# Conditioned multi-head attention layer, residual, then causal depthwise convolution, in fp32

A Trainium2 kernel in Tile, and a series of changes to it. Each change is traced through the code, then its result is given.

The kernel first builds per-channel gains and shifts from `cond`, then walks 64 units, each one batch, one pair of heads and one half of the queries. A unit computes eight score tiles on PE into the two-slot PSUM tag "s", copies them to SBUF tiles of tag "sp", takes the maximum over keys, and applies subtract, `Exp` and a running sum on Vector, Scalar and GpSimd. `values()` and `finish()` of a unit run during the next unit (those of the last unit after the loop) and write one normalised `oT` tile, which eight `Out` products later read. PE keeps the order of the code, and the lists returned by `cut` place projections, transposes, output products and stores between a unit's steps. Tags with fixed slot counts and the dependences between tiles order everything else.

## The reference

~~~python
import numpy as np
import jax
import jax.numpy as jnp
def _softmax(x, axis=-1):
    return jax.nn.softmax(x, axis=axis)
def _gelu(x):
    return jax.nn.gelu(x, approximate=True)
def _silu(x):
    return jax.nn.silu(x)
def _sigmoid(x):
    return jax.nn.sigmoid(x)
def _layernorm(x, axis=-1, eps=1e-05):
    m = jnp.mean(x, axis=axis, keepdims=True)
    v = jnp.var(x, axis=axis, keepdims=True)
    return (x - m) / jnp.sqrt(v + eps)
def _scatter_add(tgt, idx, src, axis=0):
    return tgt.at[idx].add(src)
def _segment_sum(src, seg, n):
    return jax.ops.segment_sum(src, seg, n)
kernel_name = 'mk_cond_resid_d2_seqx_r2_08221c'
def setup_inputs(seed: int=0):
    np.random.seed(seed)
    _w = jnp.asarray
    def _rec_inputs():
        import jax
        import jax.numpy as jnp
        _rk = jax.random.key(seed)
        x = -0.0003929 + 0.9999 * jax.random.normal(jax.random.fold_in(_rk, 1), (4, 1024, 1024), jnp.float32)
        _lenS = 1024 - jax.random.randint(jax.random.fold_in(_rk, 7), (4,), 0, max(1, 1024 // 4) + 1, jnp.int32)
        _lenS2 = 1024 - jax.random.randint(jax.random.fold_in(_rk, 8), (4,), 0, max(1, 1024 // 4) + 1, jnp.int32)
        cond_2048 = 0.00782532 + 1.00527 * jax.random.normal(jax.random.fold_in(_rk, 11), (4, 1024), jnp.float32)
        return (x, cond_2048)
    x, cond_2048 = _rec_inputs()
    def _L0_cond_setup():
        import jax, jax.numpy as jnp
        import numpy as np
        HEADS = 16
        EPS = 1e-06
        def _rms_norm(x, g):
            xf = x.astype(jnp.float32)
            y = xf * jax.lax.rsqrt(jnp.mean(xf * xf, axis=-1, keepdims=True) + EPS)
            return y.astype(x.dtype) * g
        key = jax.random.key(seed)
        ks = jax.random.split(key, 6)
        b, n, dim, emb_dim = (4, 1024, 1024, 1024)
        d_head = dim // HEADS
        return {'x': jax.random.normal(ks[0], (b, n, dim), jnp.float32), 'emb': jax.random.normal(ks[1], (b, 1, emb_dim), jnp.float32), 'W_emb': jax.random.normal(ks[2], (emb_dim, 2 * dim), jnp.float32) * emb_dim ** (-0.5), 'b_emb': jnp.zeros((2 * dim,), jnp.float32), 'g_norm': jnp.ones((dim,), jnp.float32), 'W_qkv': jax.random.normal(ks[3], (dim, 3 * dim), jnp.float32) * dim ** (-0.5), 'g_q': jnp.ones((d_head,), jnp.float32), 'g_k': jnp.ones((d_head,), jnp.float32), 'W_out': jax.random.normal(ks[4], (dim, dim), jnp.float32) * dim ** (-0.5)}
    _L0_cond_all = _L0_cond_setup()
    _L0_cond_in = {k: v for k, v in _L0_cond_all.items() if k in ('W_emb', 'b_emb', 'g_norm', 'W_qkv', 'g_q', 'g_k', 'W_out')}
    del _L0_cond_all
    def _L1_cond_setup():
        import jax, jax.numpy as jnp
        import numpy as np
        key = jax.random.key(seed)
        k1, k2, k3 = jax.random.split(key, 3)
        B, L, D, K = (4, 2048, 1024, 4)
        x = jax.random.normal(k1, (B, L, D), dtype=jnp.float32)
        w = jax.random.normal(k2, (K, 1, D), dtype=jnp.float32) * 0.1
        b = jax.random.normal(k3, (D,), dtype=jnp.float32) * 0.1
        return {'x': x, 'w': w, 'b': b}
    _L1_cond_all = _L1_cond_setup()
    _L1_cond_in = {k: v for k, v in _L1_cond_all.items() if k in ('b',)}
    del _L1_cond_all
    return {'x': x, 'cond_2048': cond_2048, 'L0_cond_W_emb': _L0_cond_in['W_emb'], 'L0_cond_b_emb': _L0_cond_in['b_emb'], 'L0_cond_g_norm': _L0_cond_in['g_norm'], 'L0_cond_W_qkv': _L0_cond_in['W_qkv'], 'L0_cond_g_q': _L0_cond_in['g_q'], 'L0_cond_g_k': _L0_cond_in['g_k'], 'L0_cond_W_out': _L0_cond_in['W_out'], 'L1_cond_b': _L1_cond_in['b']}
def reference(x, cond_2048, L0_cond_W_emb, L0_cond_b_emb, L0_cond_g_norm, L0_cond_W_qkv, L0_cond_g_q, L0_cond_g_k, L0_cond_W_out, L1_cond_b):
    import jax
    import jax.numpy as jnp
    def _L0_cond_ref(x, emb, W_emb, b_emb, g_norm, W_qkv, g_q, g_k, W_out):
        import jax, jax.numpy as jnp
        import numpy as np
        HEADS = 16
        EPS = 1e-06
        def _rms_norm(x, g):
            xf = x.astype(jnp.float32)
            y = xf * jax.lax.rsqrt(jnp.mean(xf * xf, axis=-1, keepdims=True) + EPS)
            return y.astype(x.dtype) * g
        b, n, dim = x.shape
        h = HEADS
        d = dim // h
        scale_shift = emb @ W_emb + b_emb
        scale, shift = jnp.split(scale_shift, 2, axis=-1)
        xn = _rms_norm(x, g_norm) * (1.0 + scale) + shift
        qkv = xn @ W_qkv
        qkv = qkv.reshape(b, n, 3, h, d)
        q, k, v = jnp.moveaxis(qkv, 2, 0)
        q = jnp.swapaxes(q, 1, 2)
        k = jnp.swapaxes(k, 1, 2)
        v = jnp.swapaxes(v, 1, 2)
        q = _rms_norm(q, g_q)
        k = _rms_norm(k, g_k)
        logits = jnp.einsum('bhqd,bhkd->bhqk', q, k) * d ** (-0.5)
        attn = jax.nn.softmax(logits, axis=-1)
        o = jnp.einsum('bhqk,bhkd->bhqd', attn, v)
        o = jnp.swapaxes(o, 1, 2).reshape(b, n, dim)
        return o + o @ W_out
    def _L1_cond_ref(x, w, b):
        import jax, jax.numpy as jnp
        import numpy as np
        K = w.shape[0]
        D = x.shape[-1]
        y = jax.lax.conv_general_dilated(x, w, window_strides=(1,), padding=[(K - 1, 0)], feature_group_count=D, dimension_numbers=('NWC', 'WIO', 'NWC'))
        return y + b
    x = x + _L0_cond_ref(x, cond_2048[:, None, :], L0_cond_W_emb, L0_cond_b_emb, L0_cond_g_norm, L0_cond_W_qkv, L0_cond_g_q, L0_cond_g_k, L0_cond_W_out)
    x = x + _L1_cond_ref(x, cond_2048[:, None, :], L1_cond_b)
    return x
_drawn_inputs = setup_inputs
def setup_inputs(seed=0):
    import zlib
    import numpy as np
    out = dict(_drawn_inputs(seed))
    spreads = {'L0_cond_b_emb': (0.0, 0.1),
     'L0_cond_g_norm': (1.0, 0.578),
     'L0_cond_g_q': (1.0, 0.6),
     'L0_cond_g_k': (1.0, 0.6)}
    factors = {}
    for name, (base, spread) in spreads.items():
        noise = np.random.default_rng([zlib.crc32(name.encode()), seed]).standard_normal(out[name].shape)
        drawn = base * np.exp(spread * noise) if base else spread * noise
        out[name] = jnp.asarray(drawn.astype(out[name].dtype))
    for name, factor in factors.items():
        out[name] = (out[name] * factor).astype(out[name].dtype)
    return out
~~~

## The kernel

This version passes the check below.

~~~python
import math
from contextlib import ExitStack
from itertools import accumulate
import concourse.bass as bass
import concourse.tile as tile
from concourse import bass_isa, mybir
from concourse.masks import make_identity
from concourse._compat import with_exitstack
F32 = mybir.dt.float32
AF = mybir.ActivationFunctionType
ALU = mybir.AluOpType
AX = mybir.AxisListType
P = 128
HEADS = 16
EPS = 1e-06
@with_exitstack
def kernel_body(
    ctx: ExitStack,
    tc: tile.TileContext,
    x: bass.AP,
    cond: bass.AP,
    w_emb: bass.AP,
    b_emb: bass.AP,
    g_norm: bass.AP,
    w_qkv: bass.AP,
    g_q: bass.AP,
    g_k: bass.AP,
    w_out: bass.AP,
    conv_b: bass.AP,
    out: bass.AP,
):
    nc = tc.nc
    B, N, DIM = x.shape
    D = DIM // HEADS
    NJ = DIM // P
    NT = N // P
    HN = N // 2
    HT = NT // 2
    TAPS = cond.shape[0]
    PAD = TAPS - 1
    W3 = 3 * P
    KH = NJ // 2
    assert 2 * D == P and HN == 512 and B == TAPS
    const = ctx.enter_context(tc.tile_pool(name="const", bufs=1))
    wpool = ctx.enter_context(tc.tile_pool(name="wpool", bufs=1))
    apool = ctx.enter_context(tc.tile_pool(name="apool", bufs=1))
    small = ctx.enter_context(tc.tile_pool(name="small", bufs=2))
    ps_s = ctx.enter_context(tc.tile_pool(name="ps_s", bufs=2, space=bass.MemoryType.PSUM))
    ps_m = ctx.enter_context(tc.tile_pool(name="ps_m", bufs=3, space=bass.MemoryType.PSUM))
    ps_a = ctx.enter_context(tc.tile_pool(name="ps_a", bufs=1, space=bass.MemoryType.PSUM))
    ctx.enter_context(tc.manual_schedule(engines={mybir.EngineType.PE}))
    turn = [0]
    def evacuate(dst, src):
        turn[0] ^= 1
        if turn[0]:
            nc.scalar.copy(dst, src)
        else:
            nc.vector.tensor_copy(dst, src)
    ident = const.tile([P, P], F32, name="ident")
    make_identity(nc, ident)
    ones = const.tile([P, D], F32, name="ones")
    nc.vector.memset(ones, 1.0)
    R_COND, R_G, R_CB, R_BE = 0, TAPS * NJ, (TAPS + 1) * NJ, (TAPS + 2) * NJ
    R_GQ = R_BE + 2 * NJ
    NR = R_GQ + 2
    rows = apool.tile([P, HN], F32, tag="junk", name="rows", bufs=1)[:NR, :P]
    nc.sync.dma_start(rows[R_COND:R_G, :], cond.rearrange("k (j p) -> (k j) p", p=P))
    nc.sync.dma_start(rows[R_G:R_CB, :], g_norm.rearrange("(j p) -> j p", p=P))
    nc.sync.dma_start(rows[R_CB:R_BE, :], conv_b.rearrange("(j p) -> j p", p=P))
    nc.sync.dma_start(rows[R_BE:R_GQ, :], b_emb.rearrange("(j p) -> j p", p=P))
    for i, g in enumerate((g_q, g_k)):
        for h in range(2):
            nc.sync.dma_start(rows[R_GQ + i : R_GQ + i + 1, h * D : (h + 1) * D], g.rearrange("(o d) -> o d", o=1))
    cols_ps = ps_m.tile([P, 512], F32, tag="m", name="cols_ps")
    nc.tensor.transpose(cols_ps[:, :NR], rows, ident[:NR, :NR])
    cols = const.tile([P, NR], F32, name="cols")
    nc.vector.tensor_copy(cols, cols_ps[:, :NR])
    condT = apool.tile([P, HN], F32, tag="rec", name="condT", bufs=1)
    condT = condT[:, : NJ * B].rearrange("p (j b) -> p j b", b=B)
    nc.vector.tensor_copy(condT, cols[:, R_COND:R_G].rearrange("p (b j) -> p j b", j=NJ))
    gqk = const.tile([P, 1], F32, name="gqk")
    nc.vector.scalar_tensor_tensor(
        gqk,
        cols[:, R_GQ : R_GQ + 1],
        1.0 / math.sqrt(D),
        cols[:, R_GQ + 1 : R_GQ + 2],
        ALU.mult,
        ALU.mult,
    )
    tap_self = const.tile([P, NJ], F32, name="tap_self")
    nc.vector.tensor_scalar_add(tap_self, cols[:, R_COND + PAD * NJ : R_G], 1.0)
    halo = const.tile([P, NJ, PAD], F32, name="halo")
    mod_sb = []
    for g in range(2):
        mod_ps = ps_s.tile([P, 2, HN], F32, tag="s", name=f"mod_ps_{g}")
        for k in range(NJ):
            we = apool.tile([P, 2, HN], F32, tag="sp", name=f"we_{g}_{k}", bufs=9)
            nc.sync.dma_start(
                we, w_emb[k * P : (k + 1) * P, g * DIM : (g + 1) * DIM].rearrange("p (h d) -> p h d", h=2)
            )
            for h in range(2):
                nc.tensor.matmul(
                    mod_ps[:B, h, :], condT[:, k, :], we[:, h, :], start=(k == 0), stop=(k == NJ - 1)
                )
        mod_sb.append(apool.tile([P, DIM], F32, tag=("mx", "sum")[g], name=f"mod_sb_{g}", bufs=1))
        evacuate(mod_sb[g][:B, :], mod_ps[:B].rearrange("p h d -> p (h d)"))
    modT_ps = ps_m.tile([P, 512], F32, tag="m", name="modT_ps")[:, : 2 * NJ * B]
    for c in range(2 * NJ):
        nc.tensor.transpose(
            modT_ps[:, c * B : (c + 1) * B], mod_sb[c // NJ][:B, c % NJ * P : (c % NJ + 1) * P], ident[:B, :B]
        )
    mod = const.tile([P, 2 * NJ, B], F32, name="mod")
    nc.vector.tensor_add(
        mod,
        modT_ps.rearrange("p (c b) -> p c b", b=B),
        cols[:, R_BE:R_GQ].unsqueeze(2).to_broadcast([P, 2 * NJ, B]),
    )
    gain = mod[:, :NJ, :]
    nc.vector.scalar_tensor_tensor(
        gain,
        mod[:, :NJ, :],
        1.0,
        cols[:, R_G:R_CB].unsqueeze(2).to_broadcast([P, NJ, B]),
        ALU.add,
        ALU.mult,
    )
    def rsqrt_(t):
        nc.scalar.activation(t, t, AF.Sqrt)
        nc.vector.reciprocal(t, t)
    class Quarter:
        def __init__(self, b, q):
            self.b, self.q = b, q
        def load(self):
            b, q = self.b, self.q
            ss = small.tile([P, 2, 2], F32, tag="ss", name=f"ss_{b}_{q}")
            rn = small.tile([P, 2], F32, tag="rn", name=f"rn_{b}_{q}")
            self.xt = {}
            for i in range(2):
                t0 = (2 * q + i) * P
                for g in range(2):
                    xt = apool.tile([P, HN], F32, tag="xt", name=f"xt_{b}_{q}_{i}_{g}", bufs=4)
                    nc.sync.dma_start(xt, x[b, t0 : t0 + P, g * HN : (g + 1) * HN])
                    sq = apool.tile([P, HN], F32, tag="junk", name=f"xsq_{b}_{q}_{i}_{g}", bufs=1)
                    nc.scalar.activation(sq, xt, AF.Square, accum_out=ss[:, i, g : g + 1])
                    self.xt[i, g] = xt
            nc.vector.tensor_add(rn, ss[:, :, 0], ss[:, :, 1])
            nc.vector.tensor_scalar(rn, rn, 1.0 / DIM, EPS, ALU.mult, ALU.add)
            rsqrt_(rn)
            for i in range(2):
                for g in range(2):
                    nc.vector.tensor_scalar_mul(self.xt[i, g], self.xt[i, g], rn[:, i : i + 1])
        def chunks(self, g):
            b, q = self.b, self.q
            if g == 0:
                self.xnT = apool.tile([P, NJ, 2 * P], F32, tag="xnT", name=f"xnT_{b}_{q}", bufs=4)
            tp = ps_m.tile([P, 2, 2 * P], F32, tag="m", name=f"xtp_{b}_{q}_{g}")
            for jj in range(2):
                j = 2 * g + jj
                for i in range(2):
                    nc.tensor.transpose(
                        tp[:, jj, i * P : (i + 1) * P],
                        self.xt[i, j // KH][:, j % KH * P : (j % KH + 1) * P],
                        ident,
                    )
            for jj in range(2):
                j = 2 * g + jj
                dst = self.xnT[:, j, :]
                s, t = gain[:, j, b : b + 1], mod[:, NJ + j, b : b + 1]
                if jj:
                    nc.scalar.activation(dst, tp[:, jj, :], AF.Identity, bias=t, scale=s)
                else:
                    nc.vector.tensor_scalar(dst, tp[:, jj, :], s, t, ALU.mult, ALU.add)
    class Pair:
        def __init__(self, b, c):
            self.b, self.c = b, c
            self.qk = {}
        def load(self):
            b, c = self.b, self.c
            self.w = []
            for kh in range(2):
                w = wpool.tile([P, KH, W3], F32, tag="w", name=f"w_{b}_{c}_{kh}", bufs=3)
                for s in range(3):
                    col = s * DIM + c * P
                    nc.sync.dma_start(
                        w[:, :, s * P : (s + 1) * P],
                        w_qkv[kh * HN : (kh + 1) * HN, col : col + P].rearrange("(k p) d -> p k d", p=P),
                    )
                self.w.append(w)
        def begin(self):
            b, c = self.b, self.c
            self.v = apool.tile([P, NT, P], F32, tag="v", name=f"v_{b}_{c}", bufs=3)
            self.qT, self.kT = {}, {}
        def project(self, t, kh):
            b, c = self.b, self.c
            if kh == 0:
                self.pm = ps_m.tile([P, 512], F32, tag="m", name=f"pqkv_{b}_{c}_{t}")
            pm = self.pm
            for k in range(kh * KH, (kh + 1) * KH):
                nc.tensor.matmul(
                    pm[:, :W3],
                    quarters[b, t // 2].xnT[:, k, t % 2 * P : (t % 2 + 1) * P],
                    self.w[k // KH][:, k % KH, :],
                    start=(k == 0),
                    stop=(k == NJ - 1),
                )
            if kh == 0:
                return
            g = t // HT
            if t % HT == 0:
                self.qk[g] = apool.tile([P, HT, 2 * P], F32, tag="qk", name=f"qk_{b}_{c}_{g}", bufs=2)
            nc.scalar.copy(self.qk[g][:, t % HT, :], pm[:, : 2 * P])
            nc.vector.tensor_copy(self.v[:, t, :], pm[:, 2 * P : W3])
            if t % HT == HT - 1:
                self.normalize(g)
        def normalize(self, g):
            b, c = self.b, self.c
            qk = self.qk[g].rearrange("p t (h d) -> p (t h) d", d=D)
            ms = small.tile([P, 4 * HT], F32, tag="ms", name=f"ms_{b}_{c}_{g}")
            for i in range(2):
                sq = apool.tile([P, 2 * HT, D], F32, tag="x", name=f"sq_{b}_{c}_{g}_{i}", bufs=6)
                nc.scalar.activation(sq, qk[:, 2 * HT * i : 2 * HT * (i + 1), :], AF.Square)
                nc.vector.tensor_reduce(ms[:, 2 * HT * i : 2 * HT * (i + 1)], sq, AX.X, ALU.add)
            nc.vector.tensor_scalar(ms, ms, 1.0 / D, EPS, ALU.mult, ALU.add)
            rsqrt_(ms)
            nc.vector.tensor_mul(qk, qk, ms.unsqueeze(2).to_broadcast([P, 4 * HT, D]))
        def transposes(self, g, s):
            b, c = self.b, self.c
            tp = ps_m.tile([P, HN], F32, tag="m", name=f"qkt_{b}_{c}_{g}_{s}")
            for i in range(HT):
                nc.tensor.transpose(
                    tp[:, i * P : (i + 1) * P], self.qk[g][:, i, s * P : (s + 1) * P], ident
                )
            tag = ("qT", "kT")[s]
            dst = apool.tile([P, HN], F32, tag=tag, name=f"{tag}_{b}_{c}_{g}", bufs=3)
            if s:
                nc.vector.tensor_scalar_mul(dst, tp, gqk)
            else:
                nc.scalar.copy(dst, tp)
            (self.qT, self.kT)[s][g] = dst
    class Unit:
        def __init__(self, pr, half):
            self.pr, self.half = pr, half
            self.name = f"{pr.b}_{pr.c}_{half}"
            self.sp = []
        def scores(self, kts):
            pr = self.pr
            for kt in kts:
                ps = ps_s.tile([P, 2, HN], F32, tag="s", name=f"s_{self.name}_{kt}")
                for h in range(2):
                    nc.tensor.matmul(
                        ps[:, h, :],
                        pr.kT[kt // HT][h * D : (h + 1) * D, kt % HT * P : (kt % HT + 1) * P],
                        pr.qT[self.half][h * D : (h + 1) * D, :],
                        start=True,
                        stop=True,
                    )
                sp = apool.tile([P, 2, HN], F32, tag="sp", name=f"sp_{self.name}_{kt}", bufs=9)
                nc.scalar.copy(sp, ps)
                self.sp.append(sp)
                if kt == 1:
                    self.mx = apool.tile([P, 2, HN], F32, tag="mx", name=f"mx_{self.name}", bufs=1)
                if kt:
                    nc.vector.tensor_max(self.mx, self.mx if kt > 1 else self.sp[0], sp)
        def maximum(self):
            self.mb = apool.tile([P, 2, HN], F32, tag="mb", name=f"mb_{self.name}", bufs=1)
            nc.gpsimd.partition_all_reduce(
                self.mb.rearrange("p h q -> p (h q)"),
                self.mx.rearrange("p h q -> p (h q)"),
                P,
                bass_isa.ReduceOp.max,
            )
        def broadcast(self):
            mb = ps_s.tile([P, 2, HN], F32, tag="s", name=f"mbp_{self.name}")
            nc.scalar.copy(mb, self.mb)
            self.mb = mb
            self.sum = apool.tile([P, 2, HN], F32, tag="sum", name=f"sum_{self.name}", bufs=1)
        def softmax(self, kts):
            for kt in kts:
                sp = self.sp[kt]
                nc.vector.tensor_sub(sp, sp, self.mb)
                nc.scalar.activation(sp, sp, AF.Exp)
                if kt:
                    nc.gpsimd.tensor_tensor(self.sum, self.sum if kt > 1 else self.sp[0], sp, ALU.add)
        def values(self, kts):
            if kts[0] == 0:
                self.pav = ps_a.tile([P, HN], F32, tag="a", name=f"pav_{self.name}")
            for kt in kts:
                for h in range(2):
                    nc.tensor.matmul(
                        self.pav[h * D : (h + 1) * D, :],
                        self.pr.v[:, kt, h * D : (h + 1) * D],
                        self.sp[kt][:, h, :],
                        start=(kt == 0),
                        stop=(kt == NT - 1),
                    )
        def finish(self):
            b, c = self.pr.b, self.pr.c
            tot = ps_m.tile([P, HN], F32, tag="m", name=f"tot_{self.name}")
            for h in range(2):
                nc.tensor.matmul(
                    tot[h * D : (h + 1) * D, :], ones, self.sum[:, h, :], start=True, stop=True
                )
            rec = apool.tile([P, HN], F32, tag="rec", name=f"rec_{self.name}", bufs=1)
            nc.vector.reciprocal(rec, tot)
            oT = apool.tile([P, HN], F32, tag="oT", name=f"oT_{self.name}", bufs=22)
            nc.vector.tensor_mul(oT, self.pav, rec)
            oTs[b, c, self.half] = oT
    class Out:
        def __init__(self, b, j, half):
            self.b, self.j, self.half = b, j, half
            self.name = f"{b}_{j}_{half}"
        def load(self):
            b, j, half = self.b, self.j, self.half
            js = slice(j * P, (j + 1) * P)
            self.xc = apool.tile([P, HT, P], F32, tag="x", name=f"xc_{self.name}", bufs=6)
            nc.sync.dma_start(
                self.xc, x[b, half * HN : (half + 1) * HN, js].rearrange("(t p) d -> p t d", p=P)
            )
            self.w = []
            for kh in range(2):
                w = wpool.tile([P, KH, P], F32, tag="wo", name=f"wo_{self.name}_{kh}", bufs=3)
                nc.sync.dma_start(w, w_out[kh * HN : (kh + 1) * HN, js].rearrange("(k p) d -> p k d", p=P))
                self.w.append(w)
            d = self.w[j // KH][:, j % KH, :]
            nc.vector.tensor_add(d, d, ident)
        def residual(self):
            xp = ps_m.tile([P, 512], F32, tag="m", name=f"xp_{self.name}")
            for i in range(HT):
                nc.tensor.transpose(xp[:, i * P : (i + 1) * P], self.xc[:, i, :], ident)
            self.x1 = apool.tile([P, PAD + HN], F32, tag="x1", name=f"x1_{self.name}", bufs=1)
            nc.scalar.copy(self.x1[:, PAD:], xp)
        def product(self, kh):
            b, j, half, x1 = self.b, self.j, self.half, self.x1
            if kh == 0:
                self.pm = ps_m.tile([P, 512], F32, tag="m", name=f"po_{self.name}")
            for k in range(kh * KH, (kh + 1) * KH):
                nc.tensor.matmul(
                    self.pm,
                    self.w[kh][:, k % KH, :],
                    oTs[b, k, half],
                    start=(k == 0),
                    stop=(k == NJ - 1),
                )
            if kh == 0:
                return
            if half:
                nc.vector.tensor_copy(x1[:, :PAD], halo[:, j, :])
            else:
                nc.vector.memset(x1[:, :PAD], 0.0)
            nc.vector.tensor_add(x1[:, PAD:], x1[:, PAD:], self.pm)
            self.y = apool.tile([P, HN], F32, tag="x", name=f"y_{self.name}", bufs=6)
            nc.scalar.activation(
                self.y,
                x1[:, PAD:],
                AF.Identity,
                bias=cols[:, R_CB + j : R_CB + j + 1],
                scale=tap_self[:, j : j + 1],
            )
            for k in range(PAD - 1, -1, -1):
                r = R_COND + k * NJ + j
                nc.vector.scalar_tensor_tensor(
                    self.y, x1[:, k : k + HN], cols[:, r : r + 1], self.y, ALU.mult, ALU.add
                )
            if half == 0:
                nc.vector.tensor_copy(halo[:, j, :], x1[:, HN : HN + PAD])
        def store(self):
            b, j, half = self.b, self.j, self.half
            tp = ps_m.tile([P, 512], F32, tag="m", name=f"otp_{self.name}")
            for i in range(HT):
                nc.tensor.transpose(
                    tp[:, i * P : (i + 1) * P], self.y[:, i * P : (i + 1) * P], ident
                )
            ot = apool.tile([P, HT, P], F32, tag="x", name=f"ot_{self.name}", bufs=6)
            evacuate(ot.rearrange("p t d -> p (t d)"), tp)
            nc.gpsimd.dma_start(
                out[b, half * HN : (half + 1) * HN, j * P : (j + 1) * P].rearrange("(t p) d -> p t d", p=P), ot
            )
    SHARES = (0.06, 0.15, 0.06, 0.30, 0.43)
    LEAD = 3
    quarters, pairs, oTs, outs = {}, {}, {}, {}
    NB = 2 * NJ
    NTILES = B * NJ * NT
    def ahead(T):
        n, t = divmod(T, NT)
        b, c = divmod(n, NJ)
        pieces = []
        if t == 0:
            pairs[b, c] = Pair(b, c)
            pieces.append((0.0, pairs[b, c].load))
        if c == 0 and t % 2 == 0:
            quarters[b, t // 2] = Quarter(b, t // 2)
            pieces.append((0.0, quarters[b, t // 2].load))
        return pieces
    def tile(T):
        n, t = divmod(T, NT)
        b, c = divmod(n, NJ)
        pieces = []
        ends, te = divmod(T - LEAD, NT)
        if ends < 0 or te % HT != HT - 1:
            turns = {}
        else:
            pr = pairs[divmod(ends, NJ)]
            turns = {s: (0.45, lambda s=s: pr.transposes(te // HT, s)) for s in range(2)}
        if turns:
            pieces.append(turns[1])
        if T < NTILES:
            pr_ = pairs[b, c]
            if t == 0:
                pieces.append((0.0, pr_.begin))
            if c == 0 and t % 2 == 0:
                for g in range(4):
                    pieces.append((0.45, lambda g=g: quarters[b, t // 2].chunks(g)))
            pieces.append((2.6, lambda: pr_.project(t, 0)))
            if turns:
                pieces.append(turns[0])
            pieces.append((2.6, lambda: pr_.project(t, 1)))
        elif turns:
            pieces.append(turns[0])
        return pieces
    def out_load(m):
        if m < B * NB and m not in outs:
            b, i = divmod(m, NB)
            outs[m] = Out(b, i % NJ, i // NJ)
            outs[m].load()
    def out_pieces(m):
        return [
            (0.0, lambda: out_load(m)),
            (0.45, lambda: outs[m].residual()),
            (0.0, lambda: out_load(m + 1)),
            (3.5, lambda: outs[m].product(0)),
            (3.5, lambda: outs[m].product(1)),
        ]
    AHEAD = 2
    plan = [2, 1, 1, 1, 1, 1, 1, 1, 1, 1, 1, 1, 1, 1, 1, 0]
    last_plan = [2, 1, 1, 1, 1, 1, 1, 1, 1, 1, 0, 1, 0, 1, 2, 1]
    assert sum(plan) == NB and sum(last_plan) == NB and len(plan) == NB
    late = []
    def store():
        while late:
            late.pop(0)()
    def between(p):
        b, i = divmod(p, NB)
        slots = []
        for T in range(4 * p + NT + LEAD, 4 * p + NT + LEAD + 4):
            slots.append(tile(T) if T < NTILES + LEAD else [])
            if T + AHEAD < NTILES:
                slots[-1] += ahead(T + AHEAD)
        pl = last_plan if b == B - 1 else plan
        ks = range(sum(pl[:i]), sum(pl[: i + 1])) if b else ()
        slots[0].append((0.45, store))
        for a, k in enumerate(ks):
            m = (b - 1) * NB + k
            slots[a] += out_pieces(m)
            if a:
                slots[a].append((0.45, store))
            slots[a].append((0.0, lambda m=m: late.append(outs[m].store)))
        return [piece for slot in slots for piece in slot]
    def cut(pieces, shares):
        ends = list(accumulate(shares))
        total = sum(t for t, _ in pieces)
        stretches, done = [[] for _ in shares], 0.0
        for t, piece in pieces:
            at = (done + t / 2) / max(total, 1e-9) * ends[-1]
            stretches[next((i for i, e in enumerate(ends) if at < e), len(ends) - 1)].append((t, piece))
            done += t
        return stretches
    def run(pieces):
        for _, piece in pieces:
            piece()
    run(ahead(0))
    for T in range(NT + LEAD):
        run(tile(T))
        run(ahead(T + AHEAD))
    LAST = (B - 1) * NB
    own = []
    for m in range(LAST, LAST + NJ - 1):
        own += out_pieces(m) + [(0.45, store), (0.0, lambda m=m: late.append(outs[m].store))]
    last = None
    for p in range(B * NB):
        unit = Unit(pairs[divmod(p // 2, NJ)], p % 2)
        stretches = cut(between(p), SHARES)
        if p == B * NB - 1:
            stretches = cut(between(p), SHARES[:2]) + cut(own, SHARES[2:])
        stretches = iter(stretches)
        def fill():
            run(next(stretches))
        unit.scores((0, 1))
        if last is not None:
            last.values(range(0, HT))
        fill()
        unit.scores((2, 3))
        fill()
        unit.scores((4, 5))
        if last is not None:
            last.values(range(HT, NT))
            last.finish()
        fill()
        unit.scores((6, 7))
        unit.maximum()
        fill()
        unit.broadcast()
        steps = [(0, 1), (2, 3), (4, 5), (6, 7)]
        for t, piece in [(1.0, lambda: None)] + next(stretches):
            piece()
            if t >= 1.0 and steps:
                unit.softmax(steps.pop(0))
        for kts in steps:
            unit.softmax(kts)
        last = unit
    last.values(range(NT))
    last.finish()
    for m in range(LAST + NJ - 1, B * NB):
        run(out_pieces(m))
        store()
        late.append(outs[m].store)
    store()
_INS = [
    "x",
    "cond_2048",
    "L0_cond_W_emb",
    "L0_cond_b_emb",
    "L0_cond_g_norm",
    "L0_cond_W_qkv",
    "L0_cond_g_q",
    "L0_cond_g_k",
    "L0_cond_W_out",
    "L1_cond_b",
]
_OUTS = [((4, 1024, 1024), "float32")]
def kernel(**inputs):
    import numpy as _np
    import concourse.bacc as _bacc
    import concourse.tile as _tile
    from concourse import mybir as _mybir
    from concourse.bass_utils import run_bass_kernel_spmd as _run
    nc = _bacc.Bacc("TRN2", target_bir_lowering=False, num_devices=1)
    arrays, args = {}, []
    for name in _INS:
        a = _np.ascontiguousarray(inputs[name])
        arrays[f"in_{name}_dram"] = a
        args.append(nc.dram_tensor(f"in_{name}_dram", a.shape, _mybir.dt.from_np(a.dtype), kind="ExternalInput").ap())
    for i, (shape, dtype) in enumerate(_OUTS):
        dt = _mybir.dt.from_np(_np.dtype(dtype))
        args.append(nc.dram_tensor(f"out_{i}_dram", shape, dt, kind="ExternalOutput").ap())
    with _tile.TileContext(nc) as tc:
        kernel_body(tc, *args)
    r = _run(nc, [arrays], core_ids=[0])
    return r.results[0]["out_0_dram"]
~~~

## The check

Each version is built for the chip and then run in the instruction-level simulator with its race detector on. The run must end, and the outputs must be finite and agree with the reference within bounds. A version can fail by a data race (a PSUM bank conflict among them), a semaphore race, a deadlock, NaN or inf, wrong values, a read of memory that it has not written, or a refusal by the build. The simulator fills memory that was never written with NaN and refuses most reads of bytes that still belong to an earlier tile. Tile gives a tile its slot at its first write; tiles of one tag take their slots in the order in which the code first writes them, while other ready work may be reordered; a deadlock over slots is found when the kernel is built.

## Change 1, to the kernel above

~~~diff
--- before.py
+++ after.py
@@ -3,7 +3,7 @@
 from itertools import accumulate
 import concourse.bass as bass
 import concourse.tile as tile
-from concourse import bass_isa, mybir
+from concourse import mybir
 from concourse.masks import make_identity
 from concourse._compat import with_exitstack
 F32 = mybir.dt.float32
@@ -242,9 +242,9 @@
             self.pr, self.half = pr, half
             self.name = f"{pr.b}_{pr.c}_{half}"
             self.sp = []
-        def scores(self, kts):
+        def scores(self):
             pr = self.pr
-            for kt in kts:
+            for kt in range(NT):
                 ps = ps_s.tile([P, 2, HN], F32, tag="s", name=f"s_{self.name}_{kt}")
                 for h in range(2):
                     nc.tensor.matmul(
@@ -255,24 +255,25 @@
                         stop=True,
                     )
                 sp = apool.tile([P, 2, HN], F32, tag="sp", name=f"sp_{self.name}_{kt}", bufs=9)
-                nc.scalar.copy(sp, ps)
+                nc.scalar.copy(sp[:, 0, :], ps[:, 0, :])
+                nc.vector.tensor_copy(sp[:, 1, :], ps[:, 1, :])
                 self.sp.append(sp)
-                if kt == 1:
-                    self.mx = apool.tile([P, 2, HN], F32, tag="mx", name=f"mx_{self.name}", bufs=1)
-                if kt:
-                    nc.vector.tensor_max(self.mx, self.mx if kt > 1 else self.sp[0], sp)
+        def running(self):
+            self.mx = apool.tile([P, 2, HN], F32, tag="mx", name=f"mx_{self.name}", bufs=1)
+            for kt in range(1, NT):
+                nc.vector.tensor_max(self.mx, self.mx if kt > 1 else self.sp[0], self.sp[kt])
         def maximum(self):
-            self.mb = apool.tile([P, 2, HN], F32, tag="mb", name=f"mb_{self.name}", bufs=1)
-            nc.gpsimd.partition_all_reduce(
-                self.mb.rearrange("p h q -> p (h q)"),
-                self.mx.rearrange("p h q -> p (h q)"),
-                P,
-                bass_isa.ReduceOp.max,
-            )
+            tp = ps_s.tile([P, 2 * HT, P], F32, tag="s", name=f"mxt_{self.name}")
+            mx = self.mx.rearrange("p h (t q) -> p (h t) q", q=P)
+            for i in range(2 * HT):
+                nc.tensor.transpose(tp[:, i, :], mx[:, i, :], ident)
+            self.m = small.tile([P, 2 * HT], F32, tag="m", name=f"m_{self.name}")
+            nc.vector.tensor_reduce(self.m, tp, AX.X, ALU.max)
         def broadcast(self):
-            mb = ps_s.tile([P, 2, HN], F32, tag="s", name=f"mbp_{self.name}")
-            nc.scalar.copy(mb, self.mb)
-            self.mb = mb
+            mb = ps_s.tile([P, 2 * HT, P], F32, tag="s", name=f"mb_{self.name}")
+            for i in range(2 * HT):
+                nc.tensor.transpose(mb[:, i, :], self.m[:, i : i + 1].to_broadcast([P, P]), ident)
+            self.mb = mb.rearrange("p (h t) q -> p h (t q)", h=2)
             self.sum = apool.tile([P, 2, HN], F32, tag="sum", name=f"sum_{self.name}", bufs=1)
         def softmax(self, kts):
             for kt in kts:
@@ -281,10 +282,9 @@
                 nc.scalar.activation(sp, sp, AF.Exp)
                 if kt:
                     nc.gpsimd.tensor_tensor(self.sum, self.sum if kt > 1 else self.sp[0], sp, ALU.add)
-        def values(self, kts):
-            if kts[0] == 0:
-                self.pav = ps_a.tile([P, HN], F32, tag="a", name=f"pav_{self.name}")
-            for kt in kts:
+        def values(self):
+            self.pav = ps_a.tile([P, HN], F32, tag="a", name=f"pav_{self.name}")
+            for kt in range(NT):
                 for h in range(2):
                     nc.tensor.matmul(
                         self.pav[h * D : (h + 1) * D, :],
@@ -302,7 +302,7 @@
                 )
             rec = apool.tile([P, HN], F32, tag="rec", name=f"rec_{self.name}", bufs=1)
             nc.vector.reciprocal(rec, tot)
-            oT = apool.tile([P, HN], F32, tag="oT", name=f"oT_{self.name}", bufs=22)
+            oT = apool.tile([P, HN], F32, tag="oT", name=f"oT_{self.name}", bufs=24)
             nc.vector.tensor_mul(oT, self.pav, rec)
             oTs[b, c, self.half] = oT
     class Out:
@@ -375,7 +375,7 @@
             nc.gpsimd.dma_start(
                 out[b, half * HN : (half + 1) * HN, j * P : (j + 1) * P].rearrange("(t p) d -> p t d", p=P), ot
             )
-    SHARES = (0.06, 0.15, 0.06, 0.30, 0.43)
+    SHARES = (0.36, 0.12, 0.52)
     LEAD = 3
     quarters, pairs, oTs, outs = {}, {}, {}, {}
     NB = 2 * NJ
@@ -478,26 +478,16 @@
     last = None
     for p in range(B * NB):
         unit = Unit(pairs[divmod(p // 2, NJ)], p % 2)
-        stretches = cut(between(p), SHARES)
-        if p == B * NB - 1:
-            stretches = cut(between(p), SHARES[:2]) + cut(own, SHARES[2:])
-        stretches = iter(stretches)
-        def fill():
-            run(next(stretches))
-        unit.scores((0, 1))
+        stretches = iter(cut(between(p) + (own if p == B * NB - 1 else []), SHARES))
         if last is not None:
-            last.values(range(0, HT))
-        fill()
-        unit.scores((2, 3))
-        fill()
-        unit.scores((4, 5))
+            last.values()
+        unit.scores()
+        unit.running()
         if last is not None:
-            last.values(range(HT, NT))
             last.finish()
-        fill()
-        unit.scores((6, 7))
+        run(next(stretches))
         unit.maximum()
-        fill()
+        run(next(stretches))
         unit.broadcast()
         steps = [(0, 1), (2, 3), (4, 5), (6, 7)]
         for t, piece in [(1.0, lambda: None)] + next(stretches):
@@ -507,7 +497,7 @@
         for kts in steps:
             unit.softmax(kts)
         last = unit
-    last.values(range(NT))
+    last.values()
     last.finish()
     for m in range(LAST + NJ - 1, B * NB):
         run(out_pieces(m))
~~~

The change groups each unit's values, scores and running maximum, splits the score copies between two engines, replaces the GpSimd reduction with PE transposes, and gives oT 24 slots. Two things are to be checked: whether mb holds, on every partition, each query's maximum over all keys, and whether finish(), placed before the unit's stretches, always gets an oT slot without a circular wait.

`running()` leaves in `mx[p, h, q]` the largest of the eight scores of query q at keys `kt * P + p`. Each of eight [128, 128] blocks, i = 4h + t, is transposed into `tp`, so queries lie on partitions. `nc.vector.tensor_reduce(self.m, tp, AX.X, ALU.max)` folds the 128 rows, and `m[q, i]` covers 8 × 128 = 1,024 keys. `broadcast()` repeats that column 128 times and transposes it, so every partition of `mb[:, i, :]` holds `m[q, i]` at q, and the rearrange restores (h, t q). Each query loses its one maximum.

An oT tile lives until the eight outs of its half have run `product`, and `finish()` of unit p-1 precedes the stretches of iteration p. With i = p mod 16, `plan` puts out 7 in i = 6 and out 15 in i = 14, where 16 + 6 = 22 and 8 + 14 = 22 tiles are live. `last_plan` puts out 15 in i = 15, where 8 + 15 = 23 are live. With 24 slots the multiply into `oT` waits for no product that comes after it in the code, so no circle can form.

Verdict: it passes the check.

Result: the version passed the check.

## Change 2, to the kernel above

~~~diff
--- before.py
+++ after.py
@@ -3,7 +3,7 @@
 from itertools import accumulate
 import concourse.bass as bass
 import concourse.tile as tile
-from concourse import bass_isa, mybir
+from concourse import mybir
 from concourse.masks import make_identity
 from concourse._compat import with_exitstack
 F32 = mybir.dt.float32
@@ -94,7 +94,7 @@
     for g in range(2):
         mod_ps = ps_s.tile([P, 2, HN], F32, tag="s", name=f"mod_ps_{g}")
         for k in range(NJ):
-            we = apool.tile([P, 2, HN], F32, tag="sp", name=f"we_{g}_{k}", bufs=9)
+            we = apool.tile([P, 2, HN], F32, tag="sp", name=f"we_{g}_{k}", bufs=10)
             nc.sync.dma_start(
                 we, w_emb[k * P : (k + 1) * P, g * DIM : (g + 1) * DIM].rearrange("p (h d) -> p h d", h=2)
             )
@@ -254,7 +254,7 @@
                         start=True,
                         stop=True,
                     )
-                sp = apool.tile([P, 2, HN], F32, tag="sp", name=f"sp_{self.name}_{kt}", bufs=9)
+                sp = apool.tile([P, 2, HN], F32, tag="sp", name=f"sp_{self.name}_{kt}", bufs=10)
                 nc.scalar.copy(sp, ps)
                 self.sp.append(sp)
                 if kt == 1:
@@ -262,17 +262,17 @@
                 if kt:
                     nc.vector.tensor_max(self.mx, self.mx if kt > 1 else self.sp[0], sp)
         def maximum(self):
-            self.mb = apool.tile([P, 2, HN], F32, tag="mb", name=f"mb_{self.name}", bufs=1)
-            nc.gpsimd.partition_all_reduce(
-                self.mb.rearrange("p h q -> p (h q)"),
-                self.mx.rearrange("p h q -> p (h q)"),
-                P,
-                bass_isa.ReduceOp.max,
-            )
+            tp = ps_s.tile([P, 2 * HT, P], F32, tag="s", name=f"mxt_{self.name}")
+            mx = self.mx.rearrange("p h (t q) -> p (h t) q", q=P)
+            for i in range(2 * HT):
+                nc.tensor.transpose(tp[:, i, :], mx[:, i, :], ident)
+            self.m = small.tile([P, 2 * HT], F32, tag="m", name=f"m_{self.name}")
+            nc.vector.tensor_reduce(self.m, tp, AX.X, ALU.max)
         def broadcast(self):
-            mb = ps_s.tile([P, 2, HN], F32, tag="s", name=f"mbp_{self.name}")
-            nc.scalar.copy(mb, self.mb)
-            self.mb = mb
+            mb = ps_s.tile([P, 2 * HT, P], F32, tag="s", name=f"mb_{self.name}")
+            for i in range(2 * HT):
+                nc.tensor.transpose(mb[:, i, :], self.m[:, i : i + 1].to_broadcast([P, P]), ident)
+            self.mb = mb.rearrange("p (h t) q -> p h (t q)", h=2)
             self.sum = apool.tile([P, 2, HN], F32, tag="sum", name=f"sum_{self.name}", bufs=1)
         def softmax(self, kts):
             for kt in kts:
@@ -375,7 +375,7 @@
             nc.gpsimd.dma_start(
                 out[b, half * HN : (half + 1) * HN, j * P : (j + 1) * P].rearrange("(t p) d -> p t d", p=P), ot
             )
-    SHARES = (0.06, 0.15, 0.06, 0.30, 0.43)
+    SHARES = (0.06, 0.15, 0.06, 0.17, 0.16, 0.40)
     LEAD = 3
     quarters, pairs, oTs, outs = {}, {}, {}, {}
     NB = 2 * NJ
@@ -496,6 +496,7 @@
             last.finish()
         fill()
         unit.scores((6, 7))
+        fill()
         unit.maximum()
         fill()
         unit.broadcast()
~~~

The change computes the maximum with PE transposes and a Vector reduction, drops the SBUF mb tile, gives tag "sp" ten slots, and adds a sixth stretch before maximum(). Two things are to be checked: whether the PSUM mb holds each query's maximum over all keys on every partition, and whether the ten sp slots fit in SBUF with the remaining tiles.

`scores()` folds the eight key tiles into `mx`, so partition p holds the maximum over keys `kt * P + p`. `maximum()` transposes the eight 128-wide query blocks into `tp` and reduces along X, which folds the remaining 128 keys: `m[q, i]` is the maximum over 1,024. `broadcast()` transposes `self.m[:, i : i + 1].to_broadcast([P, P])`; all 128 columns of that operand are equal, so all 128 output partitions hold `m[q, i]` at column q. Block i = 4h + t returns to (h, t q) in the rearrange, the layout in which `softmax()` subtracts it.

Both "sp" declarations say `bufs=10`. The tenth slot adds 4,096 bytes per partition, the dropped SBUF `mb` returns 4,096, and `m` adds 2 × 32. The total is 1,472 + 24,576 + 186,400 + 320 = 212,768 bytes, under the about 208 KiB that the Trainium skill's SBUF page leaves after the DMA scratch.

Six shares feed five `fill()` calls and the final `next(stretches)`; the last unit's lists are 2 + 4 = 6.

Verdict: it passes the check.

Result: the version passed the check.

## Change 3, on top of change 2

~~~diff
--- before.py
+++ after.py
@@ -254,13 +254,14 @@
                         start=True,
                         stop=True,
                     )
-                sp = apool.tile([P, 2, HN], F32, tag="sp", name=f"sp_{self.name}_{kt}", bufs=10)
-                nc.scalar.copy(sp, ps)
+                sp = apool.tile([P, 2, HN], F32, tag="sp", name=f"sp_{self.name}_{kt}", bufs=9)
+                nc.scalar.copy(sp[:, 0, :], ps[:, 0, :])
+                nc.vector.tensor_copy(sp[:, 1, :], ps[:, 1, :])
                 self.sp.append(sp)
-                if kt == 1:
-                    self.mx = apool.tile([P, 2, HN], F32, tag="mx", name=f"mx_{self.name}", bufs=1)
-                if kt:
-                    nc.vector.tensor_max(self.mx, self.mx if kt > 1 else self.sp[0], sp)
+        def running(self):
+            self.mx = apool.tile([P, 2, HN], F32, tag="mx", name=f"mx_{self.name}", bufs=1)
+            for kt in range(1, NT):
+                nc.vector.tensor_max(self.mx, self.mx if kt > 1 else self.sp[0], self.sp[kt])
         def maximum(self):
             tp = ps_s.tile([P, 2 * HT, P], F32, tag="s", name=f"mxt_{self.name}")
             mx = self.mx.rearrange("p h (t q) -> p (h t) q", q=P)
~~~

The change moves the running maximum from scores() into a method running(), splits the copies out of ps between two engines, and sets bufs on the sp tiles to 9. Two things are to be checked: whether each unit's mx is created and filled before maximum() reads it, and whether the we and sp declarations of tag "sp" give a consistent slot count.

`self.mx` is assigned only inside `running()`. The loop's calls on `unit` are `scores` four times, then `maximum()`, `broadcast()` and `softmax`, and `maximum()` reads `self.mx.rearrange(...)`. At p = 0 the unit therefore has no `mx` when `maximum()` begins. This is a fault, but it lies behind all four score calls of that unit.

In the version it starts from, the embedding loop declares `we` in `apool` with tag "sp" and `bufs=10`, and this diff leaves that line alone. `scores()` now declares `name=f"sp_{self.name}_{kt}", bufs=9` for the same pool and tag. The slots of a tag form one set with one count, so ten and nine cannot both describe it. The 16 `we` tiles are traced first and fix ten. The first `unit.scores((0, 1))`, at p = 0 and kt = 0, then asks for nine at the `sp = apool.tile` line. The build is refused there, three score calls before `maximum()` could miss `mx`.

Verdict: the build refuses it.

Result: the version was refused by the build.

~~~text
AssertionError: In a pool, same tags must have the same bufs, align_bytes and offset, but bufs 9 != 10 or align_bytes 32 != 32 or offset None != None for sp
  line 548, in kernel: kernel_body(tc, *args)
  line 488, in kernel_body: unit.scores((0, 1))
  line 257, in scores: sp = apool.tile([P, 2, HN], F32, tag="sp", name=f"sp_{self.name}_{kt}", bufs=9)
~~~

## Change 4, on top of change 2

~~~diff
--- before.py
+++ after.py
@@ -3,7 +3,7 @@
 from itertools import accumulate
 import concourse.bass as bass
 import concourse.tile as tile
-from concourse import mybir
+from concourse import bass_isa, mybir
 from concourse.masks import make_identity
 from concourse._compat import with_exitstack
 F32 = mybir.dt.float32
@@ -94,7 +94,7 @@
     for g in range(2):
         mod_ps = ps_s.tile([P, 2, HN], F32, tag="s", name=f"mod_ps_{g}")
         for k in range(NJ):
-            we = apool.tile([P, 2, HN], F32, tag="sp", name=f"we_{g}_{k}", bufs=10)
+            we = apool.tile([P, 2, HN], F32, tag="sp", name=f"we_{g}_{k}", bufs=9)
             nc.sync.dma_start(
                 we, w_emb[k * P : (k + 1) * P, g * DIM : (g + 1) * DIM].rearrange("p (h d) -> p h d", h=2)
             )
@@ -254,7 +254,7 @@
                         start=True,
                         stop=True,
                     )
-                sp = apool.tile([P, 2, HN], F32, tag="sp", name=f"sp_{self.name}_{kt}", bufs=10)
+                sp = apool.tile([P, 2, HN], F32, tag="sp", name=f"sp_{self.name}_{kt}", bufs=9)
                 nc.scalar.copy(sp, ps)
                 self.sp.append(sp)
                 if kt == 1:
@@ -375,7 +375,7 @@
             nc.gpsimd.dma_start(
                 out[b, half * HN : (half + 1) * HN, j * P : (j + 1) * P].rearrange("(t p) d -> p t d", p=P), ot
             )
-    SHARES = (0.06, 0.15, 0.06, 0.17, 0.16, 0.40)
+    SHARES = (0.06, 0.15, 0.06, 0.30, 0.43)
     LEAD = 3
     quarters, pairs, oTs, outs = {}, {}, {}, {}
     NB = 2 * NJ
@@ -496,7 +496,6 @@
             last.finish()
         fill()
         unit.scores((6, 7))
-        fill()
         unit.maximum()
         fill()
         unit.broadcast()
~~~

The change returns tag "sp" to nine slots and SHARES to five stretches, removes the fill() before maximum(), and restores an import, keeping the transposed maximum. Two things are to be checked: whether the scores, mxt and mb tiles share the two ps_s slots without PE waiting on its own later work, and whether every stretch is consumed exactly once, the last unit's included.

Per unit PE writes s0 to s7, `mxt` and `mb` in turn through two slots of tag "s". s0 and s1 take the slots of the last unit's `mxt` and `mb`, freed by its reduce and its eight `tensor_sub`, all on Vector. Of nine "sp" slots the last unit holds eight. The copy of s0 takes the ninth; `values(range(0, HT))`, which PE runs after s1, releases four more, for s1 to s4. s5 needs a sixth, released by `values(range(HT, NT))`, which PE runs before s6. That also serves the copies of s6 and s7, so `mx` completes. `mxt` then takes the slot of s6 and `mb` that of s7. So no PE instruction waits for a release that a later PE instruction has to give.

`SHARES` has five entries, and `cut` puts each piece into exactly one of five lists. `fill()` follows scores (0, 1), scores (2, 3), `finish()` and `maximum()`, which takes four; `next(stretches)` in the softmax loop takes the fifth. The last unit joins two lists from `SHARES[:2]` and three from `SHARES[2:]`, again five.

Verdict: it passes the check.

Result: the version passed the check.
